# A change to a kernel

A Trainium2 kernel in raw Bass. Each change is traced through the code before it is run; then its result is given, and at the end why.

## The inputs

From the reference program:

~~~python
kernel_name = 'mk_gnn_resnorm_d4_gnn_r32_8bfa0f'
~~~

The reference program's inputs, by name, type and shape:

~~~text
x: float32 [3125, 64]
src: int32 [103125]
dst: int32 [103125]
edge_attr_32: float32 [103125, 32]
edge_weight: float32 [103125]
edge_weight1: float32 [103125, 1]
L0_gnn_W1: float32 [129, 64]
L0_gnn_b1: float32 [64]
L0_gnn_W2: float32 [64, 64]
L0_gnn_b2: float32 [64]
L1_gnn_We: float32 [32, 64]
L1_gnn_be: float32 [64]
L1_gnn_W1: float32 [64, 64]
L1_gnn_b1: float32 [64]
L1_gnn_W2: float32 [64, 64]
L1_gnn_b2: float32 [64]
L1_gnn_eps_gin: float32 []
L1_gnn_gamma: float32 [64]
L1_gnn_beta: float32 [64]
L2_gnn_layer_weights: float32 [4]
~~~

## The kernel

This version passes the check below. Parts that the changes do not touch are left out, as marked.

~~~python
from contextlib import ExitStack
import numpy as np
import concourse.bass as bass
from concourse import mybir
N, F, E, ED = 3125, 64, 103125, 32
P = 128
NB = -(-N // P)
NP = NB * P
SBE = 8 * P
# ... lines 10 to 15 stand in the diff
STEP = 5
PW = 3
PAIR = 16
LEAD = 4
CH = 512
NCH = N // CH
# ... lines 22 to 32 left out
SPAN = 47
# ... lines 34 to 53 left out
PER, SLICES, PARTS = 5 * P, 5, 3
GT = 2
TILES = ((6, 7), (7,))
PER2 = len(TILES[0]) + len(TILES[1])
TABW = PARTS * NB * F // 2
# ... lines 59 to 67 left out
def build(nc, x, src, dst, eattr, ew, ew1, W1_0, b1_0, W2_0, b2_0, We, be, W1_1, b1_1, W2_1, b2_1,
# ... lines 69 to 71 left out
    ds = bass.ds
    ctx = ExitStack()
    with ctx:
# ... lines 75 to 84 left out
        def at(start, *shape, parts=P, part0=0):
            n = int(np.prod(shape))
            ap = arena[part0:part0 + parts, start:start + n]
            if len(shape) == 2:
                ap = ap.rearrange("p (a b) -> p a b", b=shape[1])
            if len(shape) == 3:
                ap = ap.rearrange("p (a b c) -> p a b c", b=shape[1], c=shape[2])
            return ap
# ... lines 93 to 105 left out
        ident = at(o_ident, P)
# ... lines 107 to 126 left out
        o_qd = take(2 * P)
# ... lines 128 to 140 left out
        codes = at(o_tab + TABW + GT * SLICES * P // 2, 2, GT, P)
# ... lines 142 to 144 left out
        G = at(o_g, 2, 8, FG)
        OH = at(o_oh, 2, 8, SPAN + 1)
        OHT = at(o_oht, 2, 4 * P, parts=2 * (SPAN + 1))
        QD = at(o_qd, 2, P, parts=2 * (SPAN + 1))
        EAT = at(o_oht, 2, 256)
        WEBD = at(o_qd, 256)
# ... lines 151 to 155 left out
        idx = at(o_idx, 2, 8).bitcast(i32)
        lo_row = at(o_lorow, NWIN, parts=1).bitcast(i32)
        t = [o_wres]
        def tmp(words):
            a = t[0]
            t[0] += words
            assert t[0] <= o_iota
            return a
        dstN = at(tmp(SBE), SBE, parts=NROW).bitcast(i32)
        srcN = at(tmp(SBE), SBE, parts=NROW).bitcast(i32)
        ewN = at(tmp(SBE), SBE, parts=NROW)
        ew1N = at(tmp(SBE), SBE, parts=NSB)
        srcI = [at(tmp(SBE), SBE, parts=NROW).bitcast(i32) for _ in range(2)]
        rec = at(tmp(4 * SBE), SBE, 4, parts=NROW)
# ... lines 170 to 175 left out
        starts = at(tmp(NWIN), NWIN, parts=NSB)
        above = at(tmp(NWIN), NWIN, parts=NSB)
        holds = at(tmp(NWIN), NWIN, parts=NSB)
        edges = at(tmp(2), 2, parts=NSB)
        below = at(tmp(CH), CH, parts=WQ)
        lohi = at(tmp(30), 30, parts=WQ)
        PQ = at(tmp(NB * P), NB, P)
# ... lines 183 to 191 stand in the diff
        genrec = at(o_tab, NT, 4)
        assert NCOL <= o_tab - o_alo and NCOL + 2 * P <= o_ew - o_g
        gen_row = at(o_agg, NCH * CH)
# ... lines 195 to 223 left out
        accS = at(take(3 * CH), 3, CH)
        accL = at(take(P), P)
        post = at(take(4 * F), 4, F)
        nsc = at(take(12 * NB), 12, NB)
        lwt = at(take(16), 16)
# ... lines 229 to 249 stand in the diff
        s = Signals()
        s.consts = sem("consts")
        s.ld_dst = sem("ld_dst")
        s.ld_src = sem("ld_src")
        s.ld_ew = sem("ld_ew")
        s.ld_ew1 = sem("ld_ew1")
        s.ld_xt = sem("ld_xt")
        s.ld_wts1 = sem("ld_wts1")
        s.ld_wtsq = sem("ld_wtsq")
        s.clear = sem("clear")
        s.ident = sem("ident")
        s.bc_t = sem("bc_t")
        s.ew_c = sem("ew_c")
        s.rec_c = sem("rec_c")
# ... lines 264 to 266 left out
        s.st_p = sem("st_p")
        s.st_q = sem("st_q")
        s.prep_v = sem("prep_v")
        s.pq_t = sem("pq_t")
        s.pq_c = sem("pq_c")
        s.tab = sem("tab")
        s.dst_c = sem("dst_c")
        s.rec_v = sem("rec_v")
# ... lines 275 to 277 left out
        s.st_rec = sem("st_rec")
# ... lines 279 to 281 left out
        s.pair_step = sem("pair_step")
        s.pair_v = two("pair_v")
# ... lines 284 to 349 left out
        R = [layer_signals(0), layer_signals(1)]
        block = ctx.enter_context(nc.Block())
        NLOOP = NCH // 2 * CH // PAIR
        NQ = NCH * CH // QC
        def edge_loop(eng, layer, superblock, quarter_end=None, after=None):
            r = R[layer]
            lead = 0 if layer else LEAD
            for i in range(lead):
                superblock(r, i, i // 2, i % 2, None, None, None, None, None, True)
                if after:
                    after(i)
            with eng.Fori(0, NLOOP // 16) as u:
                for q in range(2):
                    with eng.Fori(0, 4) as m:
                        for b in range(2):
                            h = 8 * u + 4 * q + m + lead // 2
                            kh = 8 * u + 4 * q + m + layer * (NLOOP // 2)
                            superblock(r, 2 * h + b, h, b, 2 * kh + b, kh, q, 2 * m + b, u + layer * (NLOOP // 16), True)
                    if quarter_end:
                        quarter_end(2 * u + q + layer * (NLOOP // 8), q, u + layer * (NLOOP // 16))
            for i in range(lead + NLOOP, NSB):
                k = i + NLOOP
                if layer == 0 or k >= NPAIR:
                    k = None
                superblock(r, i, i // 2, i % 2, k, None if k is None else k // 2, None, i - NLOOP, None, i + 1 < NSB)
            if layer == 1 and quarter_end:
                quarter_end(NQ, None, None)
# ... lines 377 to 387 left out
        def chunks(eng, chunk):
            with eng.Fori(0, NCH) as c:
                chunk(c, CH)
            chunk(NCH, NP - NCH * CH)
        def fetched(h, b):
# ... lines 393 to 398 stand in the diff
            for x in names:
                for each in x:
# ... lines 401 to 422 stand in the diff
                    sp.wait_ge(r.pre[b], h + 1)
                    for half in range(2):
                        sp.dma_start(QD[(SPAN + 1) * half:(SPAN + 1) * half + SPAN, b, F * half:F * half + F],
                                     d_q[ds(base, SPAN), :]).then_inc(r.qd[b], 16)
                else:
                    sp.wait_ge(r.pre[b], h + 1)
                    sp.dma_start(EAT[:, b, :], eattr[:, ds(256 * i, 256)]).then_inc(r.ea[b], 16)
                if k is not None:
                    sp.wait_ge(s.low_v, L_ROWS)
                    sp.wait_ge(s.st_rec, 16)
                    for w in range(PW):
                        lo = sp.value_load(lo_row[0:1, ds(PW * k + w, 1)], min_val=0, max_val=EP - WE)
                        if w == 0:
                            sp.wait_ge(s.pair_v[b], kh + 1)
                        sp.dma_start(wrec[:, b, w * TPW:(w + 1) * TPW, :],
                                     d_rec[ds(lo, WE), :].rearrange("(p k) f -> p k f", k=TPW)).then_inc(s.wrec[b], 16)
            def store_rec():
# ... lines 440 to 450 stand in the diff
            def general(r):
                with sp.Fori(0, NSB) as i:
                    sp.wait_ge(r.m_agg, (NCH + 1) * i + 1)
                    sp.dma_start(idx[:, 0, :], rows(src, i)).then_inc(r.m_ld, 16)
                    sp.dma_start(idx[:, 1, :], rows(dst, i)).then_inc(r.m_ld, 16)
                    if r is R[1]:
# ... lines 457 to 462 stand in the diff
                sp.wait_ge(s.hi_c, 1)
                sp.dma_start(genrec, d_rec[0:EP, :].rearrange("(p t) f -> p t f", t=NT)).then_inc(s.gen_rec, 16)
# ... lines 465 to 468 left out
                sp.dma_start(w1c, W1_0[2 * F:2 * F + 1, :].to_broadcast([P, F])).then_inc(s.gen_w1c, 16)
# ... lines 470 to 472 left out
            sp.wait_ge(s.nb_v, NB_WEBD)
# ... lines 474 to 479 stand in the diff
            for o, i_ in ((w1n, W1_1), (w2n[0:F, 0:F], W2_1), (w2n[F:F + 1, 0:F], b2_1.rearrange("(o f) -> o f", o=1)),
                          (b1n, b1_1.rearrange("(f o) -> f o", o=1)),
                          (epsn, eps_gin.rearrange("(o k) -> o k", o=1).to_broadcast([P, 1])),
                          (gam, gamma.rearrange("(o f) -> o f", o=1).to_broadcast([P, F])),
                          (bet, beta.rearrange("(o f) -> o f", o=1).to_broadcast([P, F]))):
# ... lines 485 to 517 left out
        def _(pool):
            g = nc.gpsimd
            g.memset(ident, 0.0).then_inc(s.ident, 1)
            pool.wait_ge(s.ident, 1)
# ... lines 522 to 531 stand in the diff
            g.memset(accL, 0.0).then_inc(s.consts, 1)
            g.iota(wcols0, pattern=[[STEP, PW], [1, WIN]], base=-PAIR, channel_multiplier=0, allow_small_or_imprecise_dtypes=True).then_inc(s.consts, 1)
            g.memset(aggT, 0.0).then_inc(s.consts, 1)
            def superblock(r, i, h, b, k, kh, q, mb, qh, more):
                table = d_p if r is R[0] else d_t1
                pool.wait_ge(r.idx[b], 16 * (h + 1))
                pool.wait_ge(r.seg[b], h + 1)
                pool.nop(nofuse=True)
                for j in range(TILES[b][0]):
                    g.indirect_dma_start(G[:, b, j, 0:F], None, table,
                                         bass.IndirectOffsetOnAxis(ap=idx[:, b, j:j + 1], axis=0)).then_inc(r.g[b], 16)
            pool.wait_ge(s.flag, 1)
            def general(r):
                with pool.Fori(0, NSB) as i:
                    pool.wait_ge(r.m_ld, 16 * (2 if r is R[0] else 3) * (i + 1))
                    pool.wait_ge(r.m_dst, i + 1)
                    pool.nop(nofuse=True)
                    for j in range(8):
                        g.indirect_dma_start(G[:, 0, j, 0:F], None, d_p if r is R[0] else d_t1,
                                             bass.IndirectOffsetOnAxis(ap=idx[:, 0, j:j + 1], axis=0)).then_inc(r.m_g, 16)
                    if r is R[0]:
                        for j in range(8):
                            g.indirect_dma_start(G[:, 1, j, 0:F], None, d_q,
                                                 bass.IndirectOffsetOnAxis(ap=idx[:, 1, j:j + 1], axis=0)).then_inc(r.m_g, 16)
            def general0():
                pool.wait_ge(s.st_q, 32)
                g.iota(iotaW, pattern=[[1, NP]], base=0, channel_multiplier=0, allow_small_or_imprecise_dtypes=True).then_inc(s.gen_iota, 1)
                general(R[0])
            pool.wait_ge(s.st_p, 32)
            by_order(pool, general0, lambda: edge_loop(pool, 0, superblock))
            pool.wait_ge(s.st_t1, 16)
            by_order(pool, lambda: general(R[1]), lambda: edge_loop(pool, 1, superblock))
# ... lines 564 to 570 stand in the diff
                ins.then_inc(s.prep_v, 1)
# ... lines 572 to 578 stand in the diff
            v.wait_ge(s.ident, 3)
            line = dstF[0:NSB, :]
            prep(d.tensor_scalar(bminD, ident[0:NSB, 0:NSB], line[:, 0:1], None, ALU.mult))
            assert V_IN[0] == V_MIN
            nxt = banks[4][0:NSB, 128:128 + WE]
            last = SBE - WE
            def unsorted(to, later, shift, earlier, bits_):
                v.wait_ge(s.bad, to)
                d.scalar_tensor_tensor(bits_, later, float(-shift), earlier, ALU.add, ALU.is_lt,
                                       accum_out=over[:, to:to + 1]).then_inc(s.bad, 1)
# ... lines 589 to 594 left out
            d.scalar_tensor_tensor(over[:, 3:4], nxt[:, 0:1], 0.0, dstC[:, SBE - 1:SBE], ALU.add, ALU.is_lt).then_inc(s.bad, 1)
            d.scalar_tensor_tensor(over[:, 4:5], line[:, 0:1], float(SPAN - 1), dstC[:, SBE - 1:SBE], ALU.add, ALU.is_lt).then_inc(s.bad, 1)
# ... lines 597 to 601 left out
            prep(d.tensor_copy(base_row, banks[5][0:1, 0:NSB]))
            prep(d.tensor_copy(bB, banks[5][:, 0:NSB]))
            assert V_IN[0] == V_BASE
            v.wait_ge(s.bc_t, B_DST)
            for half in range(2):
                prep(d.tensor_tensor(rel.rearrange("p (i k) -> p k i", k=8)[:, 4 * half:4 * half + 4, :],
                                     banks[half][:, 0:4 * NSB].rearrange("p (k i) -> p k i", i=NSB),
# ... lines 609 to 615 stand in the diff
            prep(d.scalar_tensor_tensor(codeT, hiT, float(-PER), srcT, ALU.mult, ALU.add))
            assert V_IN[0] == V_CODE
            v.wait_ge(s.bc_t, B_WORST)
            prep(d.tensor_reduce(worst, banks[7][0:1, 0:NSB], AX, ALU.max))
# ... lines 620 to 622 left out
            def records():
                d.tensor_scalar(srcI[0], srcN, P - 1, None, ALU.bitwise_and).then_inc(s.rec_v, 1)
                d.tensor_scalar(srcI[1], srcN, 7, None, ALU.logical_shift_right).then_inc(s.rec_v, 1)
                v.wait_ge(s.rec_v, 2)
                d.tensor_copy(rec[:, :, 0], srcI[0]).then_inc(s.rec_v, 1)
                d.tensor_copy(rec[:, :, 1], srcI[1]).then_inc(s.rec_v, 1)
# ... lines 629 to 633 left out
            def after(i):
                if i == 0:
                    low(d.scalar_tensor_tensor(edges[:, 0:1], ident[0:NSB, 0:1], -4096.0, line[:, 0:1], ALU.mult, ALU.add))
                    low(d.tensor_scalar(above, starts, edges[:, 0:1], None, ALU.is_gt))
                    low(d.scalar_tensor_tensor(holds, starts, edges[:, 1:2], above, ALU.is_le, ALU.mult))
                    assert V_LOW[0] == L_HOLDS
                    records()
                if i == 1:
                    v.wait_ge(s.low_t, 1)
                    low(d.tensor_copy(lohi[:, 0:6], banks[0][0:WQ, 0:6]))
                    assert V_LOW[0] == L_ROW0
                    for q in range(6):
                        for half in range(2):
                            v.wait_ge(s.low_t, 2 + 2 * q + half)
                            low(d.tensor_scalar(below, banks[half][0:WQ, :], first[:, q:q + 1], 0.0, ALU.is_lt, ALU.add,
                                                accum_out=lohi[:, 6 + 6 * half + q:7 + 6 * half + q]))
                if i == 2:
                    low(d.tensor_tensor(lohi[:, 18:24], lohi[:, 6:12], lohi[:, 12:18], ALU.add))
                    low(d.scalar_tensor_tensor(lohi[:, 18:24], lohi[:, 0:6], float(SBE), lohi[:, 18:24], ALU.mult, ALU.add))
                    low(d.tensor_scalar(lohi[:, 24:30], lohi[:, 18:24], float(-SBE), float(EP - WE), ALU.add, ALU.min))
                    assert V_LOW[0] == L_LOW
                    v.wait_ge(s.low_t, 14)
                    for half in range(2):
                        low(d.tensor_copy(lo_row.rearrange("p (a q) -> p q a", q=6)[:, 3 * half:3 * half + 3, :],
                                          banks[half][0:1, 0:3 * WQ].rearrange("p (q a) -> p q a", a=WQ)))
                    assert V_LOW[0] == L_ROWS
# ... lines 660 to 677 left out
            def source_one_hot(r, h, b):
                v.wait_ge(r.code[b], 16 * (h + 1))
                n = len(TILES[b])
                d.tensor_tensor(SOH[:, 0:n], codes[:, b, GT - n:GT].unsqueeze(2).to_broadcast([P, n, SLICES, P]),
                                qtab.unsqueeze(1).unsqueeze(3).to_broadcast([P, n, SLICES, P]), ALU.is_equal).then_inc(r.soh, 1)
            def select(r, i, h, b):
                for z, tile in enumerate(TILES[b]):
                    v.wait_ge(r.y, fetched(h, b) + z + 1)
                    d.scalar_tensor_tensor(psY[z], iota[:, 0:SLICES].unsqueeze(2).to_broadcast([P, SLICES, F]), hiS[:, tile - 8 + GT, ds(i, 1)], psY[z],
                                           ALU.is_equal, ALU.mult).then_inc(r.sel, 1)
                for z, tile in enumerate(TILES[b]):
                    v.wait_ge(r.sel, 2 * fetched(h, b) + z + 1)
                    d.tensor_reduce(G[:, b, tile, 0:F], psY[z].rearrange("p r f -> p f r"), AX, ALU.add).then_inc(r.sel, 1)
            def pair_low(k, kh, b):
                v.wait_ge(s.wrec[b], 16 * PW * (kh + 1))
                v.wait_ge(s.pair_t[b], kh + 1)
# ... lines 694 to 696 left out
                v.wait_ge(s.pair_v[bp], hp + 1)
                v.wait_ge(s.pair_step, 5 * k + 1)
                d.tensor_scalar(wcols, wcols, float(PAIR), None, ALU.add).then_inc(s.pair_step, 1)
                d.tensor_tensor(alo[:, b], bc(0, P), iotaP.unsqueeze(1).to_broadcast([P, PT, P]), ALU.is_equal).then_inc(s.pair_step, 1)
                d.tensor_tensor(hi1, bc(1, NB), iotaP[:, 0:NB].unsqueeze(1).to_broadcast([P, PT, NB]), ALU.is_equal).then_inc(s.pair_step, 1)
            def pair_outer(k, kh, b):
                w_ = wrec[:, b]
                bc = lambda f, n: w_[:, :, f:f + 1].to_broadcast([P, PT, n])
                v.wait_ge(s.pair_step, 5 * k + 1 + 1)
                d.tensor_tensor(dsel.rearrange("p (w t) j -> p w t j", w=PW),
                                w_[:, :, 2:3].rearrange("p (w t) o -> p w t o", w=PW).to_broadcast([P, PW, TPW, WIN]),
                                wcols.rearrange("p (w j) -> p w j", w=PW).unsqueeze(2).to_broadcast([P, PW, TPW, WIN]),
                                ALU.is_equal).then_inc(s.pair_step, 1)
                v.wait_ge(s.pair_step, 5 * k + 4 + 1)
                d.tensor_tensor(dsel, dsel, bc(3, WIN), ALU.mult).then_inc(s.pair_step, 1)
                v.wait_ge(s.pair_step, 5 * k + 5 + 1)
                d.tensor_tensor(outer[:, b].rearrange("p t (c j) -> p t c j", j=WIN),
                                hi1.unsqueeze(3).to_broadcast([P, PT, NB, WIN]),
                                dsel.unsqueeze(2).to_broadcast([P, PT, NB, WIN]), ALU.mult).then_inc(s.pair_v[b], 1)
            def superblock(r, i, h, b, k, kh, q, mb, qh, more):
# ... lines 717 to 738 stand in the diff
                for b in range(2):
                    prep(d.memset(G[:, b, :, F:F + 1], 1.0))
                prep(d.tensor_copy(qtab, qtab0))
# ... lines 742 to 747 stand in the diff
                v.wait_ge(s.gen_step, steps * n + 1)
                d.tensor_scalar(gen_n, gen_n, 1.0, None, ALU.add).then_inc(s.gen_step, 1)
                with v.Fori(0, NT // 2) as h:
                    for b in range(2):
                        v.wait_ge(s.gen_mm[b], NT // 2 * n + h + 1)
                        d.tensor_tensor(genB[b], iotaW[:, 0:NCOL], genrec[:, ds(2 * h + b, 1), 2].to_broadcast([P, NCOL]),
                                        ALU.is_equal).then_inc(s.gen_op[b], 1)
                        v.wait_ge(s.gen_step, steps * n + 4 * h + (2 * b + 2))
                        d.tensor_copy(gen_cur[b], genrec[:, ds(2 * h + b, 1), :].rearrange("p o f -> p (o f)")).then_inc(s.gen_step, 1)
# ... lines 757 to 760 left out
            def general(r):
                steps = 5 if r is R[0] else 3
                with v.Fori(0, NSB) as i:
                    v.wait_ge(r.m_ld, 16 * (2 if r is R[0] else 3) * (i + 1))
                    v.wait_ge(r.m_agg, (NCH + 1) * i + 1)
                    d.tensor_copy(dcol, idx[:, 1, :]).then_inc(r.m_step, 1)
                    d.tensor_copy(wcol, ewflat[:, ds(8 * i, 8)]).then_inc(r.m_step, 1)
                    d.tensor_scalar(idx[:, 1, :], idx[:, 1, :], NP - 1, None, ALU.min).then_inc(r.m_dst, 1)
                    v.wait_ge(r.m_g, P * (2 if r is R[0] else 1) * (i + 1))
                    g0, g1 = G[:, 0, :, 0:F], G[:, 1, :, 0:F]
                    if r is R[0]:
                        d.tensor_tensor(g0, g0, g1, ALU.add).then_inc(r.m_step, 1)
                        v.wait_ge(r.m_step, steps * i + 3)
                        d.tensor_tensor(g1, w1c.unsqueeze(1).to_broadcast([P, 8, F]), wcol.unsqueeze(2).to_broadcast([P, 8, F]), ALU.mult).then_inc(r.m_step, 1)
                        v.wait_ge(r.m_step, steps * i + 4)
# ... lines 776 to 782 stand in the diff
                        for k in range(8):
                            v.wait_ge(r.m_mm[k % 2], 4 * (NCH + 1) * i + 4 * c + (k // 2 + 1))
                            d.tensor_tensor(genOH[k % 2][:, 0:w_], iotaW[:, ds(CH * c, w_)], dcol[:, k:k + 1].to_broadcast([P, w_]),
# ... lines 786 to 788 left out
                        v.wait_ge(r.m_agg, (NCH + 1) * i + c + 1)
                        d.tensor_tensor(aggT[:, ds(CH * c, w_)], psSeg[:, 0:w_], aggT[:, ds(CH * c, w_)], ALU.add).then_inc(r.m_agg, 1)
                    chunks(v, chunk)
                v.wait_ge(r.m_agg, (NCH + 1) * NSB + 1)
# ... lines 793 to 833 left out
            link(d.memset(WEBD, 0.0))
# ... lines 835 to 837 left out
            v.wait_ge(s.ld_w, 16)
            v.wait_ge(s.st_t1, 16)
# ... lines 840 to 845 stand in the diff
            def link2(ins):
                cnt[0] += 1
# ... lines 848 to 917 left out
            def post_chunks(k, old, new, steps):
                for t_, c in enumerate(CORDER):
                    n = 4 if c < NCH else 1
                    lo_ = 4 * c
# ... lines 922 to 982 left out
        @block.scalar
# ... lines 984 to 994 stand in the diff
                    row = (SPAN + 1) * half + SPAN
                    act.dma_start(QD[row:row + 1, b, F * half:F * half + F], W1_0[2 * F:2 * F + 1, :]).then_inc(s.ld_wtsq, 16)
# ... lines 997 to 1000 left out
            for g4 in range(7):
                n = min(4, NB - 4 * g4)
                act.wait_ge(s.pq_t, g4 + 1)
                a.activation(PQ[:, 4 * g4:4 * g4 + n, :].rearrange("p a f -> p (a f)"), banks[2 + g4 % 2][:, 0:P * n], ACT.Copy).then_inc(s.pq_c, 1)
            def cast(z, from_):
                a.activation(X[:, :, z, :, :].rearrange("p a r f -> p r a f"), from_.rearrange("p (r a) f -> p r a f", a=SLICES),
# ... lines 1007 to 1012 stand in the diff
                             banks[2 + half][:, 0:4 * NSB].rearrange("p (k i) -> p k i", i=NSB), ACT.Copy).then_inc(s.ew_c, 1)
            act.wait_ge(s.bc_t, B_HI)
            a.activation(hiS, banks[5][:, 0:GT * NSB].rearrange("p (z i) -> p z i", z=GT), ACT.Copy).then_inc(s.hi_c, 1)
# ... lines 1016 to 1021 stand in the diff
            act.wait_ge(s.prep_v, V_DST)
            a.activation(rec[:, :, 2], dstF, ACT.Copy).then_inc(s.rec_c, 1)
            act.wait_ge(s.ld_ew, 16)
            a.activation(rec[:, :, 3], ewN, ACT.Copy).then_inc(s.rec_c, 1)
            act.dma_start(xa, x.rearrange("(a p) f -> p a f", p=P)).then_inc(s.ld_x, 16)
            act.dma_start(beB, be.rearrange("(o f) -> o f", o=1).to_broadcast([P, F])).then_inc(s.ld_wts, 16)
            def product_copy(r, h, b):
                act.wait_ge(r.tr[b], h + 1 + 1)
                act.wait_ge(r.pre[b], h + 1)
                a.activation(OHT[:, b, :], psT[0:2 * (SPAN + 1), :], ACT.Copy).then_inc(r.trc[b], 1)
            def superblock(r, i, h, b, k, kh, q, mb, qh, more):
                act.wait_ge(r.add[b], h + 1 + 1)
                rows_ = G[:, b, :, 0:F]
                a.activation(rows_, rows_, ACT.Relu).then_inc(r.relu[b], 1)
                hn, bn = following(h, b)
                if more and r is R[0]:
                    product_copy(r, hn, bn)
                if k is not None:
                    act.wait_ge(s.pair_t[b], kh + 1 + 1)
                    prod = psW[b].rearrange("p (c j) -> p c j", j=PAIR)
                    if q is not None:
                        act.wait_ge(s.stg[q], 16 * qh + 16)
                        a.activation(Wres[:, :, ds(PAIR * k, PAIR)], prod[:, 0:RES, :], ACT.Copy).then_inc(s.pair_e[b], 1)
                        a.activation(stage[:, q, :, ds(PAIR * mb, PAIR)], prod[:, RES:NB, :], ACT.Copy).then_inc(s.pair_e[b], 1)
# ... lines 1046 to 1048 left out
            def quarter_end(Q, q, qh):
# ... lines 1050 to 1053 left out
                act.dma_start(d_w[:, ds(Q, 1), :, :].rearrange("p o a e -> p o (a e)"),
                              stage[:, q:q + 1, :, :].rearrange("p o a e -> p o (a e)")).then_inc(s.stg[q], 16)
            def norm(v_sem, v_at, y, tmp_, sc, a_sem):
                act.wait_ge(v_sem, v_at)
# ... lines 1058 to 1067 stand in the diff
                for c in range(NCH + 1):
                    if resident:
                        w_ = CH if c < NCH else LASTW
                        to = Wres[:, ds(n, 1), CH * c:CH * c + w_].rearrange("p o e -> p (o e)")
                        a.activation(to, banks[c][:, 0:w_], ACT.Copy).then_inc(s.gen_out, 1)
                    elif c < NCH:
                        a.activation(gen_row[:, CH * c:CH * c + CH], banks[c][:, :], ACT.Copy).then_inc(s.gen_out, 1)
                    else:
                        a.activation(W6[:, ds(n - RES, 1), :].rearrange("p o e -> p (o e)"), banks[c][:, 0:LASTW], ACT.Copy).then_inc(s.gen_out, 1)
# ... lines 1077 to 1081 left out
            def general0():
                act.wait_ge(s.st_p, 32)
                act.wait_ge(s.st_q, 32)
# ... lines 1085 to 1095 left out
            for g4 in range(7):
                w_ = min(CH, NP - CH * g4)
                act.wait_ge(s.nc_t, NCT_X1 + g4 + 1)
                a.activation(h1T[0:F, CH * g4:CH * g4 + w_], banks[(4 + g4) % 7][0:F, 0:w_], ACT.Relu, bias=b1n).then_inc(s.nc_a, 1)
# ... lines 1100 to 1135 left out
        def _(pe):
            t = nc.tensor
            start_rings(pe, [s.pair_t, s.gen_mm] + [x for r in R for x in ((r.pre, r.tr, r.seg, r.m_mm) if r is R[0] else (r.pre, r.seg, r.m_mm))])
            pe.wait_ge(s.ident, 3)
# ... lines 1140 to 1142 left out
            t.matmul(banks[4][0:NSB, 128:128 + WE], ident[0:NROW, 1:NSB + 1], dstF[:, 0:WE], start=True, stop=True).then_inc(s.bc_t, 1)
            pe.wait_ge(s.prep_v, V_MIN)
            t.matmul(banks[5][:, 0:NSB], onesM[0:NSB, :], bminD, start=True, stop=True).then_inc(s.bc_t, 1)
            def by_edge(bank, rows_, sem_):
# ... lines 1147 to 1151 left out
            pe.wait_ge(s.ld_xt, 16)
            pe.wait_ge(s.clear, 3)
            pe.wait_ge(s.ld_wts1, WTS1)
            for g4 in range(7):
                if g4 >= 2:
                    pe.wait_ge(s.pq_c, g4 - 1)
                for n in range(4 * g4, min(4 * g4 + 4, NB)):
                    last = t.matmul(banks[2 + g4 % 2][:, P * (n % 4):P * (n % 4) + P], xT[0:F + 1, P * n:P * n + P],
# ... lines 1160 to 1162 left out
            t.transpose(banks[7][0:1, 0:NSB], over[:, 5:6], ident[0:NSB, 0:NSB]).then_inc(s.bc_t, 1)
            pe.wait_ge(s.ld_ew1, 16)
            pe.wait_ge(s.pq_c, 7)
# ... lines 1166 to 1172 stand in the diff
                hp, bp = (h, 1) if b == 0 else (h + 1, 0)
                pe.wait_ge(r.oh[b], 2 * h + 2)
                for j in range(4):
                    last = t.transpose(psT[0:2 * (SPAN + 1), P * j:P * j + P],
                                       OH[:, b, 2 * j:2 * j + 2, :].rearrange("p k c -> p (k c)"), ident)
                last.then_inc(r.tr[b], 1)
            def products(r, h, b):
                pe.wait_ge(r.add[b], h + 1)
                if r is R[0]:
# ... lines 1182 to 1198 stand in the diff
                    last.then_inc(r.y, 1)
            def superblock(r, i, h, b, k, kh, q, mb, qh, more):
                hn, bn = following(h, b)
                if more and r is R[0]:
                    pe.wait_ge(r.trc[b], h + 1)
                    transposes(r, hn, bn)
                pe.wait_ge(r.relu[b], h + 1)
                pe.wait_ge(r.oh[b], 2 * h + 2)
                pe.wait_ge(r.agg[b], h + 1)
                for j in range(8):
                    last = t.matmul(psSeg[0:F + 1, 64 * b:64 * b + SPAN], G[:, b, j, 0:F + 1], OH[:, b, j, 0:SPAN],
                                    start=j == 0, stop=j == 7)
# ... lines 1211 to 1217 stand in the diff
                    prod = psW[b].rearrange("p (c j) -> p c j", j=PAIR)
                    for w in range(PW):
                        for j in range(TPW):
# ... lines 1221 to 1226 stand in the diff
                    pe.wait_ge(s.low_v, L_HOLDS)
                    for q in range(6):
                        last = t.matmul(banks[0][0:WQ, q:q + 1], each(above, q), ones[0:NSB, :], start=True, stop=True)
                    last.then_inc(s.low_t, 1)
                if i == 1:
                    for q in range(6):
                        for half in range(2):
                            pe.wait_ge(s.low_v, L_ROW0 + (2 * (q - 1) + half + 1 if q else 0))
                            t.matmul(banks[half][0:WQ, :], each(holds, q), dstF[0:NSB, CH * half:CH * half + CH],
                                     start=True, stop=True).then_inc(s.low_t, 1)
                if i == 2:
                    pe.wait_ge(s.low_v, L_LOW)
                    for q in range(6):
                        last = t.transpose(banks[q // 3][0:1, WQ * (q % 3):WQ * (q % 3) + WQ], lohi[:, 24 + q:25 + q], ident[0:WQ, 0:WQ])
                    last.then_inc(s.low_t, 1)
            def ordered(layer):
                if layer == 0:
                    transposes(R[layer], 0, 0)
# ... lines 1245 to 1250 stand in the diff
                for b in range(2):
                    pe.wait_ge(s.pair_e[b], (NPAIR if layer else NLOOP) + 1)
# ... lines 1253 to 1266 left out
            def general(r):
                with pe.Fori(0, NSB) as i:
# ... lines 1269 to 1275 stand in the diff
                    def chunk(c, w_):
                        pe.wait_ge(r.m_agg, (NCH + 1) * i + c + 1)
                        for k in range(8):
                            pe.wait_ge(r.m_oh[k % 2], 4 * (NCH + 1) * i + 4 * c + (k // 2 + 1))
                            beside = ones if r is R[0] else wcol[:, k:k + 1]
                            t.matmul(psSeg[0:F, 0:w_], G[:, 0, k, 0:F], genOH[k % 2][:, 0:w_], start=k == 0, stop=k == 7)
                            t.matmul(psSeg[F:P, 0:w_], beside.to_broadcast([P, F]), genOH[k % 2][:, 0:w_],
                                     start=k == 0, stop=k == 7).then_inc(r.m_mm[k % 2], 1)
                    chunks(pe, chunk)
                pe.wait_ge(r.m_agg, (NCH + 1) * NSB + 1)
# ... lines 1286 to 1294 left out
            for g5 in range(5):
                for n in range(5):
                    lo_ = P * (5 * g5 + n)
# ... lines 1298 to 1311 left out
            for g5 in range(5):
                for n in range(5):
                    lo_ = P * (5 * g5 + n)
# ... lines 1315 to 1317 left out
            for g5 in range(5):
                for n in range(5):
                    lo_ = P * (5 * g5 + n)
# ... lines 1321 to 1377 left out
def kernel(**inputs):
# ... lines 1379 to 1384 left out
    for name in _INS:
# ... lines 1386 to 1390 left out
        if name in pads:
            rows, fill = pads[name]
# ... lines 1393 to 1404 left out
~~~

## The check

Each version is built for the chip and then run in the instruction-level simulator with its race detector on. The run must end, and the outputs must be finite and agree with the reference within bounds. A version can fail by a data race, a semaphore race, a deadlock, NaN or inf, wrong values, a read of memory that it has not written, or a refusal by the build. The simulator fills memory that was never written with NaN and refuses most reads of bytes that still belong to an earlier tile.

## Change 1, to the kernel above

~~~diff
--- before.py
+++ after.py
@@ -10,6 +10,7 @@
 NSB = -(-E // SBE)
 EP = NSB * SBE
 NT = EP // P
+NCODE = NSB + 1
 NROW = 16 * -(-NSB // 16)
 EPL = NROW * SBE
 WIN = 6
@@ -183,9 +184,9 @@
         xT = at(tmp(NP), NP)
         rest0 = at(tmp(NB * F), NB, F)
         rest1 = at(o_alo, NB, F)
-        srcT = at(tmp(GT * P), GT, P, parts=NSB)
-        hiT = at(tmp(GT * P), GT, P, parts=NSB)
-        codeT = at(tmp(GT * P), GT, P, parts=NSB)
+        srcT = at(tmp(GT * P), GT, P, parts=NCODE)
+        hiT = at(tmp(GT * P), GT, P, parts=NCODE)
+        codeT = at(tmp(GT * P), GT, P, parts=NCODE)
         iotaW = at(o_stage, NP)
         genB = [at(o_alo, NCOL), at(o_g, NCOL)]
         genA = [at(o_g + NCOL + P * b, P) for b in range(2)]
@@ -229,21 +230,21 @@
         deg_str = at(take((NCH + 1) * STR), NCH + 1, STR)
         banks = [ctx.enter_context(nc.psum_tensor(f"bank{i}", [P, CH], f32)) for i in range(8)]
         psW = [banks[0][:, 0:NB * PAIR], banks[1][:, 0:NB * PAIR]]
-        psPre = [banks[2], banks[3]]
+        psPre = banks[2]
         psT = banks[4]
         psSeg = banks[5]
         iotaP = banks[7][:, P:2 * P]
         wcols = banks[7][:, 0:PW * WIN]
         dsel = banks[7][:, 32:32 + PT * WIN].rearrange("p (a b) -> p a b", b=WIN)
         qtab = banks[7][:, 80:80 + SLICES]
-        psY = [x_.rearrange("p (r f) -> p r f", f=F) for x_ in (banks[6][:, 0:SLICES * F], banks[5][:, CH - SLICES * F:CH])]
+        psY = [x_.rearrange("p (r f) -> p r f", f=F) for x_ in (banks[6][:, 0:SLICES * F], banks[3][:, 0:SLICES * F])]
         def dram(name, shape, dt=f32):
             return nc.dram_tensor(name, shape, dt, kind="Internal").ap()
         d_p = dram("d_p", [NP, F])
         d_q = dram("d_q", [NP, F])
         d_t1 = dram("d_t1", [NP, F])
         d_rec = dram("d_rec", [EPL, 4])
-        d_code = dram("d_code", [NSB, GT * P])
+        d_code = dram("d_code", [NCODE, GT * P])
         d_w = dram("d_w", [P, NCH * CH // QC, STR, QC])
         def two(name):
             return [sem(name + "_0"), sem(name + "_1")]
@@ -393,6 +394,8 @@
             return PER2 * h + b * len(TILES[0])
         def following(h, b):
             return (h, 1) if b == 0 else (h + 1, 0)
+        def exists(r, i):
+            return not isinstance(i, int) or i < (NCODE if r is R[0] else NSB)
         def rows(t, i):
             return t.rearrange("(i p k) -> i p k", p=P, k=8)[ds(i, 1), :, :].rearrange("o p k -> p (o k)")
         def start_rings(eng, names):
@@ -401,22 +404,28 @@
                     eng.sem_inc(each, 1)
         @block.sync
         def _(sp):
-            sp.dma_start(dstN, dst.rearrange("(p e) -> p e", e=SBE)).then_inc(s.ld_dst, 16)
+            sp.dma_start(xT[0:F, :], xt).then_inc(s.ld_xt, 16)
             sp.dma_start(srcN, src.rearrange("(p e) -> p e", e=SBE)).then_inc(s.ld_src, 16)
+            for b in range(2):
+                sp.dma_start(idx[:, b, :], rows(src, b)).then_inc(R[0].idx[b], 16)
+            sp.dma_start(ew1N, ew1.rearrange("(p e) -> p e", e=SBE)[0:NSB, :]).then_inc(s.ld_ew1, 16)
             sp.dma_start(ewN, ew.rearrange("(p e) -> p e", e=SBE)).then_inc(s.ld_ew, 16)
-            sp.dma_start(ew1N, ew1.rearrange("(p e) -> p e", e=SBE)[0:NSB, :]).then_inc(s.ld_ew1, 16)
-            for to, cols, st in ((d_p, slice(0, F), s.st_p), (d_q, slice(F, P), s.st_q)):
-                for done, lo_, hi_ in ((4, 0, 16), (7, 16, NB)):
-                    sp.wait_ge(s.pq_c, done)
-                    sp.dma_start(to.rearrange("(a p) f -> p a f", p=P)[:, lo_:hi_, :], PQ[:, lo_:hi_, cols]).then_inc(st, 16)
             sp.wait_ge(s.prep_v, V_CODE)
             sp.dma_start(d_code, codeT.rearrange("p z e -> p (z e)")).then_inc(s.st_code, 16)
+            for done, lo_, hi_ in ((4, 0, 16), (7, 16, NB)):
+                sp.wait_ge(s.pq_c, done)
+                sp.dma_start(d_p.rearrange("(a p) f -> p a f", p=P)[:, lo_:hi_, :], PQ[:, lo_:hi_, 0:F]).then_inc(s.st_p, 16)
             sp.wait_ge(s.flag, 1)
             sp.wait_ge(s.st_code, 16)
+            def load_code(r, i, b):
+                sp.wait_ge(r.soh, i)
+                sp.dma_start(codes[:, b, :, :].rearrange("p z e -> p (z e)"), d_code[ds(i, 1), :].to_broadcast([P, GT * P])).then_inc(r.code[b], 16)
             def superblock(r, i, h, b, k, kh, q, mb, qh, more):
-                sp.wait_ge(r.add[b], h + 1)
-                sp.dma_start(idx[:, b, :], rows(src, i)).then_inc(r.idx[b], 16)
-                sp.dma_start(codes[:, b, :, :].rearrange("p z e -> p (z e)"), d_code[ds(i, 1), :].to_broadcast([P, GT * P])).then_inc(r.code[b], 16)
+                if r is R[1] or not isinstance(i, int) or i >= 2:
+                    sp.wait_ge(r.add[b], h + 1)
+                    sp.dma_start(idx[:, b, :], rows(src, i)).then_inc(r.idx[b], 16)
+                if exists(r, i + 1):
+                    load_code(r, i + 1, 1 - b)
                 if r is R[0]:
                     base = sp.value_load(base_row[0:1, ds(i, 1)], min_val=0, max_val=N - 1)
                     sp.wait_ge(s.st_q, 32)
@@ -440,11 +449,9 @@
                 sp.wait_ge(s.rec_v, 4)
                 sp.wait_ge(s.rec_c, 2)
                 sp.dma_start(d_rec.rearrange("(p e) f -> p e f", e=SBE), rec).then_inc(s.st_rec, 16)
-            def after(i):
-                if i == 1:
-                    store_rec()
             def ordered0():
-                edge_loop(sp, 0, superblock, None, after)
+                sp.dma_start(codes[:, 0, :, :].rearrange("p z e -> p (z e)"), d_code[0:1, :].to_broadcast([P, GT * P])).then_inc(R[0].code[0], 16)
+                edge_loop(sp, 0, superblock)
                 sp.wait_ge(R[0].oh[0], 2 * (NSB // 2 + 1))
                 sp.wait_ge(R[0].oh[1], 2 * (NSB // 2))
                 sp.wait_ge(R[0].pre[0], NSB // 2 + 1 + 1)
@@ -457,6 +464,8 @@
                         sp.dma_start(EAT[:, 0, :], eattr[:, ds(256 * i, 256)]).then_inc(r.m_ld, 16)
                 sp.wait_ge(r.m_agg, (NCH + 1) * NSB + 1)
             def general0():
+                for b in range(2):
+                    sp.wait_ge(R[0].idx[b], 16)
                 store_rec()
                 sp.wait_ge(s.st_rec, 16)
                 sp.wait_ge(s.tab, 5)
@@ -474,6 +483,7 @@
             for j in range(4):
                 sp.dma_start(WEBD[ED * j:ED * j + ED, F * j:F * j + F], We).then_inc(s.ld_we, 16)
             def ordered1():
+                sp.dma_start(codes[:, 0, :, :].rearrange("p z e -> p (z e)"), d_code[0:1, :].to_broadcast([P, GT * P])).then_inc(R[1].code[0], 16)
                 edge_loop(sp, 1, superblock)
             by_order(sp, lambda: general(R[1]), ordered1)
             sp.wait_ge(s.nc_v, 1)
@@ -522,10 +532,13 @@
             g.affine_select(out=ident, in_=ident, compare_op=ALU.not_equal, fill=1.0, base=0,
                             pattern=[[-1, P]], channel_multiplier=1).then_inc(s.ident, 1)
             g.memset(ones, 1.0).then_inc(s.ident, 1)
-            g.memset(at(o_qd, 2, P), 0.0).then_inc(s.clear, 1)
+            pool.wait_ge(s.ident, 3)
+            g.memset(xT[F:F + 1, :], 1.0).then_inc(s.clear, 1)
+            pool.wait_ge(s.clear, 2)
             g.iota(iota, pattern=[[1, P]], base=0, channel_multiplier=0, allow_small_or_imprecise_dtypes=True).then_inc(s.consts, 1)
             pool.wait_ge(s.ld_dst, 16)
             g.tensor_scalar(dstC, dstN[0:NSB, :], float(N - 1), None, ALU.min).then_inc(s.dst_c, 1)
+            g.memset(at(o_qd, 2, P), 0.0).then_inc(s.clear, 1)
             g.iota(first, pattern=[[PAIR, 2], [STEP, PW]], base=0, channel_multiplier=2 * PAIR, allow_small_or_imprecise_dtypes=True).then_inc(s.consts, 1)
             g.iota(starts, pattern=[[PAIR, NPAIR], [STEP, PW]], base=0, channel_multiplier=0, allow_small_or_imprecise_dtypes=True).then_inc(s.consts, 1)
             g.iota(qtab0, pattern=[[P, SLICES]], base=0, channel_multiplier=1, allow_small_or_imprecise_dtypes=True).then_inc(s.consts, 1)
@@ -564,7 +577,7 @@
         @block.vector
         def _(v):
             d = nc.vector
-            start_rings(v, [s.pair_v, [s.pair_step]] + [x for r in R for x in (r.agg, r.add, [r.m_agg])])
+            start_rings(v, [s.pair_v, [s.pair_step]] + [x for r in R for x in (r.agg, r.add, [r.m_agg, r.soh])])
             V_IN = [0]
             def prep(ins):
                 V_IN[0] += 1
@@ -572,7 +585,6 @@
                 v.wait_ge(s.prep_v, V_IN[0])
             d.memset(w1ab[F:F + 1, :], 0.0).then_inc(s.clear1, 1)
             d.memset(w2p, 0.0).then_inc(s.clear, 1)
-            d.memset(xT[F:F + 1, :], 1.0).then_inc(s.clear, 1)
             v.wait_ge(s.ld_dst, 16)
             prep(d.tensor_copy(dstF, dstN))
             assert V_IN[0] == V_DST
@@ -609,7 +621,7 @@
                                      bB.unsqueeze(1).to_broadcast([P, 4, NSB]), ALU.subtract))
             assert V_IN[0] == V_REL
             v.wait_ge(s.ld_src, 16)
-            prep(d.tensor_copy(srcT, srcN[0:NSB, :].rearrange("p (q k) -> p k q", k=8)[:, 8 - GT:8, :]))
+            prep(d.tensor_copy(srcT, srcN[0:NCODE, :].rearrange("p (q k) -> p k q", k=8)[:, 8 - GT:8, :]))
             prep(d.tensor_scalar(hiT, srcT, float(PER), None, ALU.is_ge))
             for part in range(2, SLICES):
                 prep(d.scalar_tensor_tensor(hiT, srcT, float(PER * part), hiT, ALU.is_ge, ALU.add))
@@ -717,22 +729,24 @@
                 base = v.value_load(base_row[0:1, ds(i, 1)], min_val=0, max_val=N - 1)
                 if k is not None:
                     pair_low(k, kh, b)
-                select(r, i, h, b)
                 v.wait_ge(r.sel, 2 * fetched(h, b) + 2 * len(TILES[b]))
                 v.wait_ge(r.pre[b], h + 1 + 1)
                 v.wait_ge(r.g[b], 16 * TILES[b][0] * (h + 1))
                 rows_ = G[:, b, :, 0:F]
-                d.tensor_tensor(rows_, psPre[b].rearrange("p (k f) -> p k f", f=F), rows_, ALU.add).then_inc(r.add[b], 1)
+                d.tensor_tensor(rows_, psPre.rearrange("p (k f) -> p k f", f=F), rows_, ALU.add).then_inc(r.add[b], 1)
                 hn, bn = following(h, b)
                 if more:
                     one_hots(r, i + 1, hn, bn)
-                    source_one_hot(r, hn, bn)
+                if k is not None:
+                    pair_outer(k, kh, b)
+                if more:
+                    select(r, i + 1, hn, bn)
                 v.wait_ge(r.seg[b], h + 1 + 1)
                 v.wait_ge(r.agg[bn], hn + 1)
                 cols = aggT[0:F + 1, ds(base, SPAN)]
                 d.tensor_tensor(cols, psSeg[0:F + 1, 64 * b:64 * b + SPAN], cols, ALU.add).then_inc(r.agg[b], 1)
-                if k is not None:
-                    pair_outer(k, kh, b)
+                if exists(r, i + 2):
+                    source_one_hot(r, h + 1, b)
             def ordered0():
                 prep(d.tensor_copy(wcols, wcols0))
                 prep(d.tensor_copy(iotaP, iota))
@@ -742,6 +756,8 @@
                 v.wait_ge(s.hi_c, 1)
                 one_hots(R[0], 0, 0, 0)
                 source_one_hot(R[0], 0, 0)
+                select(R[0], 0, 0, 0)
+                source_one_hot(R[0], 0, 1)
                 edge_loop(v, 0, superblock, None, after)
             def gen_block(n, resident):
                 steps = 2 * NT + 1
@@ -776,7 +792,7 @@
                         d.tensor_tensor(g0, g0, g1, ALU.add).then_inc(r.m_step, 1)
                     else:
                         v.wait_ge(r.m_pre, i + 1)
-                        d.tensor_tensor(g0, psPre[0].rearrange("p (k f) -> p k f", f=F), g0, ALU.add).then_inc(r.m_step, 1)
+                        d.tensor_tensor(g0, psPre.rearrange("p (k f) -> p k f", f=F), g0, ALU.add).then_inc(r.m_step, 1)
                     v.wait_ge(r.m_step, steps * i + steps)
                     d.tensor_scalar(g0, g0, 0.0, None, ALU.max).then_inc(r.m_msg, 1)
                     def chunk(c, w_):
@@ -840,6 +856,8 @@
             def ordered1():
                 one_hots(R[1], 0, 0, 0)
                 source_one_hot(R[1], 0, 0)
+                select(R[1], 0, 0, 0)
+                source_one_hot(R[1], 0, 1)
                 edge_loop(v, 1, superblock)
             by_order(v, lambda: general(R[1]), ordered1)
             cnt[0] = 0
@@ -984,11 +1002,11 @@
         def _(act):
             a = nc.scalar
             start_rings(act, [s.pair_e, [s.gen_out]])
+            act.dma_start(dstN, dst.rearrange("(p e) -> p e", e=SBE)).then_inc(s.ld_dst, 16)
             act.dma_start(w1ab[0:F, 0:F], W1_0[0:F, :]).then_inc(s.ld_wts1, 16)
             act.dma_start(w1ab[0:F, F:P], W1_0[F:2 * F, :]).then_inc(s.ld_wts1, 16)
             act.wait_ge(s.clear1, 1)
             act.dma_start(w1ab[F:F + 1, F:P], b1_0.rearrange("(o f) -> o f", o=1)).then_inc(s.ld_wts1, 16)
-            act.dma_start(xT[0:F, :], xt).then_inc(s.ld_xt, 16)
             act.wait_ge(s.clear, 3)
             for b in range(2):
                 for half in range(2):
@@ -1007,6 +1025,9 @@
                              ACT.Copy).then_inc(s.tab, 1)
             act.wait_ge(s.pq_c, 7)
             cast(0, PQ[:, :, 0:F])
+            def store_q(lo_, hi_):
+                act.dma_start(d_q.rearrange("(a p) f -> p a f", p=P)[:, lo_:hi_, :], PQ[:, lo_:hi_, F:P]).then_inc(s.st_q, 16)
+            store_q(0, 16)
             act.wait_ge(s.bc_t, B_EW)
             for half in range(2):
                 a.activation(ewall.rearrange("p i k -> p k i")[:, 4 * half:4 * half + 4, :],
@@ -1016,6 +1037,8 @@
             def casts(layer, rest):
                 act.wait_ge(s.tab, 5 * layer + 2)
                 cast(1, rest)
+                if layer == 0:
+                    store_q(16, NB)
                 act.wait_ge(s.tab, 5 * layer + 4)
                 cast(2, rest)
             casts(0, rest0)
@@ -1058,10 +1081,15 @@
                 a.activation(tmp_, y, ACT.Square).then_inc(a_sem, 1)
                 act.wait_ge(v_sem, v_at + 2)
                 a.activation(sc[:, 4, :], sc[:, 3, :], ACT.Sqrt).then_inc(a_sem, 1)
+            def after(i):
+                if i == 0:
+                    act.wait_ge(s.rec_v, 4)
+                    act.wait_ge(s.rec_c, 2)
+                    act.dma_start(d_rec.rearrange("(p e) f -> p e f", e=SBE), rec).then_inc(s.st_rec, 16)
             def ordered(layer):
                 if layer == 0:
                     product_copy(R[layer], 0, 0)
-                edge_loop(act, layer, superblock, quarter_end)
+                edge_loop(act, layer, superblock, quarter_end, None if layer else after)
             def gen_block(n, resident):
                 for b in range(2):
                     act.wait_ge(s.gen_mm[b], NT // 2 * n + (NT // 2 + 1))
@@ -1166,7 +1194,7 @@
             by_edge(2, ew1N, s.bc_t)
             pe.wait_ge(s.prep_v, V_CODE)
             for z in range(GT):
-                last = t.transpose(banks[5][:, NSB * z:NSB * z + NSB], hiT[:, z, :], ident[0:NSB, 0:NSB])
+                last = t.transpose(banks[5][:, NSB * z:NSB * z + NSB], hiT[0:NSB, z, :], ident[0:NSB, 0:NSB])
             last.then_inc(s.bc_t, 1)
             pe.wait_ge(s.ld_wtsq, WTSQ)
             def transposes(r, h, b):
@@ -1182,17 +1210,15 @@
                     pe.wait_ge(r.trc[b], h + 1)
                     pe.wait_ge(r.qd[b], 32 * (h + 1))
                     for j in range(4):
-                        last = t.matmul(psPre[b][:, P * j:P * j + P], OHT[:, b, P * j:P * j + P], QD[:, b, :], start=True, stop=True)
+                        last = t.matmul(psPre[:, P * j:P * j + P], OHT[:, b, P * j:P * j + P], QD[:, b, :], start=True, stop=True)
                 else:
                     pe.wait_ge(r.ea[b], 16 * (h + 1))
                     for j in range(2):
-                        last = t.matmul(psPre[b][:, 2 * P * j:2 * P * j + 2 * P], EAT[:, b, P * j:P * j + P], WEBD, start=True, stop=True)
+                        last = t.matmul(psPre[:, 2 * P * j:2 * P * j + 2 * P], EAT[:, b, P * j:P * j + P], WEBD, start=True, stop=True)
                 last.then_inc(r.pre[b], 1)
-            def gather(r, i, bn, b=None, h=None):
-                pe.wait_ge(r.soh, i + 1)
-                for g in range(len(TILES[bn])):
-                    if g == 1 and b is not None:
-                        pe.wait_ge(r.agg[b], h + 1 + 1)
+            def gather(r, i, b):
+                pe.wait_ge(r.soh, i + 1 + 1)
+                for g in range(len(TILES[b])):
                     for a_ in range(SLICES):
                         for z in range(PARTS):
                             last = t.matmul(psY[g], SOH[:, g, a_, :], X[:, a_, z, :, :], start=a_ == z == 0, stop=a_ == SLICES - 1 and z == PARTS - 1)
@@ -1211,7 +1237,6 @@
                 last.then_inc(r.seg[b], 1)
                 if more:
                     products(r, hn, bn)
-                    gather(r, i + 1, bn, b, h)
                 if k is not None:
                     pe.wait_ge(s.pair_v[b], kh + 1 + 1)
                     pe.wait_ge(s.pair_e[b], 2 * kh + 1)
@@ -1221,6 +1246,8 @@
                             last = t.matmul(prod[:, :, STEP * w:STEP * w + WIN], alo[:, b, TPW * w + j, :],
                                             outer[:, b, TPW * w + j, :].rearrange("p (c j) -> p c j", j=WIN), start=j == 0, stop=j == TPW - 1)
                     last.then_inc(s.pair_t[b], 1)
+                if exists(r, i + 2):
+                    gather(r, i + 2, b)
             def after(i):
                 each = lambda x_, q: x_.rearrange("p (a q) -> p q a", q=6)[:, q, :]
                 if i == 0:
@@ -1245,6 +1272,7 @@
                 products(R[layer], 0, 0)
                 pe.wait_ge(s.tab, 5 * layer + 5)
                 gather(R[layer], 0, 0)
+                gather(R[layer], 1, 1)
                 edge_loop(pe, layer, superblock, None, None if layer else after)
                 pe.wait_ge(R[layer].agg[0], NSB // 2 + 1 + 1)
                 pe.wait_ge(R[layer].agg[1], NSB // 2 + 1)
@@ -1269,7 +1297,7 @@
                     if r is R[1]:
                         pe.wait_ge(r.m_ld, 48 * (i + 1))
                         for j in range(2):
-                            last = t.matmul(psPre[0][:, 2 * P * j:2 * P * j + 2 * P], EAT[:, 0, P * j:P * j + P], WEBD, start=True, stop=True)
+                            last = t.matmul(psPre[:, 2 * P * j:2 * P * j + 2 * P], EAT[:, 0, P * j:P * j + P], WEBD, start=True, stop=True)
                         last.then_inc(r.m_pre, 1)
                     pe.wait_ge(r.m_msg, i + 1)
                     pe.nop(nofuse=True)
~~~

### Trace

1. Hunks in order.
   - `NCODE = NSB + 1`. `srcT`, `hiT` and `codeT` grow to NCODE partitions, and so does `d_code`.
   - `psPre` becomes bank 2 alone. `psY[1]` moves from bank 5 to bank 3.
   - `exists` is new.
   - sp: `xT`, `srcN` and two `idx` loads come first. The d_q stores leave sp, and `store_rec` leaves its ordered path. `load_code` waits on `r.soh`. Layer 1 gets a first code load.
   - pool: memsets `xT` row F, waits on `clear` 2, and memsets QD later.
   - vector: `r.soh` joins the rings. `select` runs one superblock ahead, `source_one_hot` two ahead, and `pair_outer` moves up.
   - scalar: loads dst, stores d_q, stores rec in `after(0)`.
   - PE: `hiT[0:NSB]`, a single `psPre`, `gather` two ahead, and the wait on `agg` inside gather is removed.

2. Constants. E = 103125 and SBE = 1024 give NSB = 101, NCODE = 102, NROW = 112 and NLOOP = 3·512/16 = 96. Layer 0 runs i = 0..3, then 4..99 symbolic, then 100. Layer 1 runs 0..95 symbolic, then 96..100. Partition 101 of `srcN` lies within 112, and the load fills all 112. Free sizes in the arena do not change. The transpose takes `hiT[0:NSB]` against a 101×101 identity, so its shapes agree.

3. Do code indices stay in bounds? In layer 0 the sp loop loads i+1 ≤ 100, and the tail i = 100 passes `101 < 102` and loads row 101, the last row. Vector at i = 99 builds one-hot 101 and PE gathers 101; at i = 100, `exists(102)` is false on both. Vector waits `code[1]` ≥ 16·51, and the loads 1, 3, …, 101 number 51. In layer 1 the loads, one-hots and gathers all stop at 100. Counts match on the three engines.

4. The `soh` count. The ring gives 1, and one-hot j raises it to j+2. `gather(j)` waits j+2. `load_code(j)` waits j, so one-hot j−2, the last reader of that codes buffer, is done. For j = 1 the initial 1 suffices; for j = 101, one-hot 99 comes from vector superblock 97. Each layer's code row 0 needs no earlier release in its own sequence. Layer 1's is issued after the `nb_v` wait, beyond layer 0's readers.

5. Can SOH be overwritten while PE reads it? `source_one_hot(i+2)` follows `select(i+1)`, which waits `r.y` ≥ `fetched + z + 1` for each tile of gather i+1. That closes SOH, at the start too: `select(R[0], 0, 0, 0)` precedes one-hot 1.

6. Can `gather(i+2)` overwrite psY before `select(i+1)` has read it? The gather waits for the `soh` increment of an instruction behind the reduces in the vector queue. No `sel` wait lies between. The Trainium skill's PSUM page calls VectorE's queue strict FIFO. The old odd-superblock psSeg hand-off also took add's completion to cover the earlier agg read, since its one-tile gather never met the `agg` wait. The same kind of FIFO completion is used here.

7. The removed wait `pe.wait_ge(r.agg[b], h + 1 + 1)` guarded bank 5 for `psY[1]`. That tile is now in bank 3. Does psSeg itself lose protection? PE seg i waits `relu[b]` ≥ h+1. Relu i waits add i, which vector issues after agg i−1. So PE does not write bank 5 while vector reads it.

8. With one `psPre`, `products(i+1)` waits `add[bn]` ≥ hn+1, which covers only add i−1. Is add i covered? PE has already waited `r.relu[b], h + 1`; relu has no printed initial increment, so this proves relu i and hence add i. Vector's read of bank 2 is finished.

9. Bank 3's earlier tenants are the PQ products and the ewall copy, both read by scalar. The first gather follows `s.tab` 5, whose last cast comes after those scalar reads. In layer 1, `tab` 10 depends on t1, which needs all nodes. Width is 5·64 = 320 fp32, within the 512 of a bank.

10. Is there a cycle? At start, PE does transpose 0, products 0 and gather 0; vector does select 0 and then one-hot 1, which needs `code[1]`. sp superblock 0 issues that load before its `st_q` wait. PE gather 1 then runs, and vector superblock 0 can select 1. Its one-hot 2 needs `load_code(2)` in sp superblock 1, which waits only `soh` ≥ 2. In steady state sp superblock i+1 needs add i−1 and, through sp superblock i, pre i−2 and pair outer k−2, all earlier. At i = 4 the waits for L_ROWS and `st_rec` follow `load_code(5)`; vector's `after(2)` and scalar's `after(0)` supply them. `pair_outer` precedes select, and the PE pair product precedes gather i+2, so neither blocks the other.

11. `sel` counts: select 0 leaves 4 and superblock 0 waits 4. Select 100 runs at i = 99 and brings the count to 304, as superblock 100 waits for (300 + 4). G's buffer bn was released by vector's own `seg` wait in superblock i−1.

12. Early `idx` loads: 0 and 1 go to separate buffers. Load 2 waits `add[0]` ≥ 2, after the gather that used idx 0. `general0` waits for both before reuse. The start of `o_idx` is in a left-out line.

13. `clear`: w2p gives 1, xT row gives 1, QD gives 1. The pool wait for 2 can be met only by the first two, since QD is behind it. QD also needs `ld_dst`, which scalar issues before it waits on `clear`. The xT row is partition 64, separate from the DMA's 0..63.

14. `st_q` gets 16 + 16 from scalar after `pq_c` 7, and users wait 32. The `rec` store waits `rec_v` 4 and `rec_c` 2, all four columns. Wres writes follow wrec, which follows `st_rec`, so rec's bytes are not overwritten early.

15. Gather 101 is unused work: no select reads it, and PE issues it before seg 100, which gates the node stage. Its source row feeds no output.

16. Weighing: no fault follows from the printed lines. The riskiest new access is PE's write of the shared `psPre`, closed by `pe.wait_ge(r.relu[b], h + 1)`. Next is psY reuse, closed by `pe.wait_ge(r.soh, i + 1 + 1)` with vector's FIFO. The forecast is a pass.

Verdict before the run: it passes the check (chance of passing: 86 in 100).

### Result

The version passed the check. It also gave the right result on a Trainium2 chip.

## Why change 1 passed

A near version failed with a data race:

~~~text
RaceCondition: Serialization hazard (Pool instruction with Q7 core 4 writing SBUF partitions 64-79 then Pool instruction with Q7 core 0 writing SBUF partitions 64-79): the earlier instruction is Pool instruction #8 and engine Pool is only synchronized with Pool instructions through #5 when the current instruction issues; two Q7 cores both reading, or both writing, the same 16 SBUF partitions at the same time can corrupt data and hang the Pool engine (seen on trn2 hardware). Make the Pool engine wait for the earlier instruction's completion before it issues the current one.
Earlier instruction:
[cut]
~~~

From that version to this one (the hunks that bear on the fault; 9 others are left out):

~~~diff
--- before.py
+++ after.py
@@ -532,5 +533,7 @@
                             pattern=[[-1, P]], channel_multiplier=1).then_inc(s.ident, 1)
             g.memset(ones, 1.0).then_inc(s.ident, 1)
+            pool.wait_ge(s.ident, 3)
             g.memset(xT[F:F + 1, :], 1.0).then_inc(s.clear, 1)
+            pool.wait_ge(s.clear, 2)
             g.iota(iota, pattern=[[1, P]], base=0, channel_multiplier=0, allow_small_or_imprecise_dtypes=True).then_inc(s.consts, 1)
             pool.wait_ge(s.ld_dst, 16)
~~~

The weak place is Pool's start. `g.memset(xT[F:F + 1, :], 1.0)` writes a single row at partition 64. By the settled rule, Pool cores are counted from the operand's start partition, so core 0 writes that row. In an instruction starting at partition 0 and covering all 128, core 4 writes partitions 64-79. The Trainium skill's GPSIMD page says consecutive Pool instructions are no barrier between cores.

`pool.wait_ge(s.ident, 3)` completes both `ident` writes and the `ones` memset before the row is written. `pool.wait_ge(s.clear, 2)` completes the row before `iota`, where core 4 could write the same partitions. That count needs both the `w2p` and the row memset, because the third `clear` increment is queued behind the wait.

The near version had the same row memset without either wait. Its message names core 4, then core 0, both writing 64-79, which is the first crossing. The earlier instruction, #8, is likely the `ones` memset or the `affine_select`, since the operands are cut from the message. The reverse crossing, row then `iota`, was not run.

The rule comes from the message. In the kernel before the change, VectorE wrote the row, so this pair of Pool writes did not exist.

The trace in hindsight. The forecast was right. Step 13 came nearest: it proved that `clear` 2 can be met only by the `w2p` and row memsets, but treated the waits as a counting matter. It compared the row only with the DMA's partitions 0..63 and never named the Pool core crossing, so the most fragile place went unclosed. Steps 3, 4, 7, 8 and 11 recount correctly: 51 loads into the odd codes buffer, `soh` at j+2, `sel` at 304. With steps 5 and 6 they close the new look-ahead and the shared `psPre`. Step 9's dependence of layer 1's table on t1 and step 12's `idx` placement rest on left-out lines; the pass shows no fault there. The clean simulator run also answers step 10's question about a cycle.

To carry over. When an instruction on a few partitions with a nonzero start moves to Pool, map its cores from its start partition and compare them with the neighbouring Pool instructions.
